# A change to a kernel

A Trainium2 kernel in Tile for eight cores. Each change is traced through the code before it is run; then its result is given, and at the end why.

## The inputs

From the reference program:

~~~python
kernel_name = 'mk_adaln_d1_jaxref_r8_ee359a'
~~~

The reference program's inputs, by name, type and shape, before any split over the cores:

~~~text
L0_attn_x: bfloat16 [4, 256, 512]
L0_attn_Wq: bfloat16 [512, 512]
L0_attn_Wk: bfloat16 [512, 128]
L0_attn_Wv: bfloat16 [512, 128]
L0_attn_Wo: bfloat16 [512, 512]
L0_ffn_w12: bfloat16 [1024, 512]
L0_ffn_b12: bfloat16 [1024]
L0_ffn_w3: bfloat16 [512, 512]
L0_ffn_b3: bfloat16 [512]
L0_c: bfloat16 [4, 512]
L0_wmod: bfloat16 [512, 3072]
~~~

## The kernel

This version passes the check below.

~~~python
import numpy as np
import ml_dtypes
import concourse.bass as bass
from concourse import mybir
from concourse.libnrt import (
    TRN2_NUM_CORES_PER_NODE,
    PhysicalAddress,
    get_dma_mask_from_physical,
    logical_to_physical_core_id,
)
A = mybir.ActivationFunctionType
O = mybir.AluOpType
BF = mybir.dt.bfloat16
F32 = mybir.dt.float32
CORES = ("core_a", "core_b", "hbm")
GROUPS = [list(range(8))]
def input_shard_spec():
    return {
        "L0_attn_x": (("core_a", "core_b"), None, None),
        "L0_ffn_w12": (CORES, None),
        "L0_ffn_w3": (CORES, None),
        "L0_wmod": (None, CORES),
    }
def _consts():
    inv = 1.0 / 10000.0 ** (np.arange(0, 16, 2) / 16.0)
    rot = np.zeros((128, 128), np.float32)
    for j in range(4):
        b = 32 * j
        for r in range(8):
            for a, c in ((r, r), (r + 24, r), (r + 8, r + 8), (r + 16, r + 8),
                         (r + 8, r + 16), (r + 16, r + 16), (r, r + 24), (r + 24, r + 24)):
                rot[b + a, b + c] = 1.0
    perm = np.zeros((2, 128, 256), np.float32)
    rest = np.zeros((2, 128, 256 + 128 + 128), np.float32)
    for h in range(2):
        order = [np.arange(64) + 64 * blk for blk in (h, 1 - h, 3 - h, 2 + h)]
        t0 = np.concatenate(order[:2])
        t1 = np.concatenate(order[2:])
        tok = np.concatenate([t0, t1])
        ang = tok[None, :] * inv[:, None]
        cos, sin = np.cos(ang), np.sin(ang)
        rest[h, :, 0:256] = np.tile(np.concatenate([cos, cos, sin, -sin], 0), (4, 1))
        for k, t in enumerate((t0, t1)):
            perm[h, t - 128 * k, 128 * k + np.arange(128)] = 1.0
            rest[h, :, 256 + 64 * k:320 + 64 * k] = t[:, None] <= t[None, :64]
        rest[h, :, 384:512] = rot
    return perm.astype(ml_dtypes.bfloat16), rest.astype(ml_dtypes.bfloat16)
def kernel(tc, ins, outs):
    E = mybir.EngineType
    with (
        tc.sbuf_pool(name="sb", bufs=1) as sb,
        tc.psum_pool(name="ps", bufs=1) as ps,
        tc.manual_schedule(engines={E.PE, E.Activation, E.DVE, E.Pool, E.SP}),
    ):
        _body(tc, ins, outs, sb, ps)
def _body(tc, ins, outs, sb, ps):
    nc = tc.nc
    E = mybir.EngineType
    pe, dve, act, pool, sp = nc.tensor, nc.vector, nc.scalar, nc.gpsimd, nc.sync
    ins = {k: v[tuple(slice(None) for _ in v.shape)] for k, v in ins.items()}
    x, out = ins["L0_attn_x"], outs[0][:, :, :]
    cperm, crest = _consts()
    cperm = nc.inline_tensor(cperm, name="adaln_perm")
    crest = nc.inline_tensor(crest, name="adaln_rest")
    def T(name, shape, dt=BF, **kw):
        return sb.tile(shape, dt, name=name, **kw)
    def S(name, dt=F32):
        return ps.tile([128, 2, 512 if dt is F32 else 1024], dt, tag="S", bufs=2, name=name)
    def OB(name, shape, dt=F32):
        return ps.tile(list(shape), dt, tag="o", bufs=2, name=name)
    def TB(name, shape, dt=F32):
        return ps.tile(list(shape), dt, tag="t", bufs=2, name=name)
    ones = T("ones", [128, 512])
    onef = T("onef", [128, 1], F32)
    eps = T("eps", [128, 1], F32)
    vz = T("vz", [128, 2, 8, 48])
    oz = T("oz", [128, 48])
    every = T("every", [128, 7, 512])
    ident = T("ident", [128, 128])
    sel = T("sel", [8, 8, 128])
    c16 = T("c16", [16, 128])
    wm = T("wm", [128, 4, 384])
    xt = [T(f"x{k}", [128, 512]) for k in range(2)]
    pmt = T("pmt", [128, 256])
    cst = T("cst", [128, 512])
    wk = T("wk", [128, 4, 128])
    wv = T("wv", [128, 4, 128])
    wq = [T(f"wq{s}", [128, 4, 256]) for s in range(2)]
    wo = T("wo", [128, 4, 512])
    w12s = T("w12s", [128, 512])
    w3s = T("w3s", [64, 512])
    b12 = T("b12", [1, 1024])
    b3 = T("b3", [1, 512])
    kp = "(c p) f -> p c f"
    wmd = ins["L0_wmod"].rearrange(kp, p=128)
    wqd = ins["L0_attn_Wq"].rearrange(kp, p=128)
    sp.dma_start(out=xt[0][:], in_=x[0, 0:128, :])
    sp.dma_start(out=xt[1][:], in_=x[0, 128:256, :])
    pool.dma_start(out=c16[:], in_=ins["L0_c"].rearrange("b (c p) -> (b c) p", p=128))
    sp.dma_start(out=wm[:, 0:2], in_=wmd[:, 0:2])
    sp.dma_start(out=wm[:, 2:4], in_=wmd[:, 2:4])
    pid = sp.partition_id()
    h01 = pid % 2
    sp.dma_start(out=pmt[:], in_=cperm[bass.ds(h01, 1), :, :].rearrange("o p f -> (o p) f"))
    sp.dma_start(out=wq[0][:], in_=wqd[:, :, 0:256])
    act.preload_act_table(A.Silu)
    rope = cst[:, 0:256]
    mask = [cst[:, 256:320], cst[:, 320:384]]
    rotP = cst[:, 384:512]
    perm = [pmt[:, 0:128], pmt[:, 128:256]]
    dve.memset(ones[:].bitcast(mybir.dt.int32), 0x3F803F80)
    dve.memset(vz[:].bitcast(F32), 0.0)
    dve.memset(oz[:].bitcast(F32), 0.0)
    dve.memset(oz[:, 16:32], 1.0)
    pool.affine_select(out=ident[:], in_=ones[:, 0:128], pattern=[[-1, 128]], compare_op=O.is_equal,
                       fill=0.0, base=0, channel_multiplier=1)
    pool.dma_start(out=wk[:], in_=ins["L0_attn_Wk"].rearrange(kp, p=128))
    pool.memset(eps[:], 1e-5)
    pool.memset(onef[:], 1.0)
    b3g = T("b3g", [128, 512])
    row0 = T("row0", [128, 128])
    pool.memset(b3g[:].bitcast(F32), 0.0)
    pool.memset(row0[:].bitcast(F32), 0.0)
    pool.memset(row0[0:1, :], 1.0)
    pool.memset(every[:].bitcast(F32), 0.0)
    dve.tensor_copy(sel[:], ident[0:8, 0:8].unsqueeze(2).to_broadcast([8, 8, 128]))
    early = S("early")
    def warm(n, cols=512):
        for _ in range(n):
            pe.matmul(early[:, 0, 0:cols], ones[:, 0:128], ones[:, 0:cols], start=True, stop=True)
    warm(5)
    sc16 = T("sc16", [16, 128])
    sct = T("sct", [128, 4, 4])
    act.activation(sc16[:], c16[:], A.Silu)
    act.preload_act_table_set("natural_log_exp_and_others")
    warm(1)
    pct = TB("pct", (128, 16), BF)
    pe.transpose(pct[:], sc16[:], ident[0:16, 0:16])
    mv = [T(f"mv{k}", [128, 2], F32) for k in range(3)]
    rs = [T(f"rs{k}", [128, 1], F32) for k in range(3)]
    rs01 = T("rs01", [128, 2], F32)
    hn = [[T(f"hn{k}{b}", [128, 256]) for b in range(2)] for k in range(2)]
    xc = [T(f"xc{k}", [128, 256], F32) for k in range(2)]
    def stats(k, srcs):
        st = T(f"st{k}", [128, len(srcs), 6], F32)
        for i, src in enumerate(srcs):
            dve.bn_stats(st[:, i, :], src)
        dve.bn_aggr(mv[k][:], st[:].rearrange("p n s -> p (n s)"))
    st = T("st", [128, 2, 6], F32)
    mv01 = T("mv01", [128, 2, 2], F32)
    dve.bn_stats(st[:, 0, :], xt[0][:])
    dve.bn_stats(st[:, 1, :], xt[1][:])
    dve.bn_aggr(mv01[:, 0, :], st[:, 0, :])
    dve.tensor_copy(sct[:], pct[:].rearrange("p (b c) -> p c b", b=4))
    dve.bn_aggr(mv01[:, 1, :], st[:, 1, :])
    for k in range(2):
        dve.tensor_scalar(xc[k][:], xt[k][:, 256:512], mv01[:, k, 0:1], None, op0=O.subtract)
    warm(1)
    warm(1, 128)
    pm = TB("pm", (128, 3, 4))
    def pm_mm(k):
        for j in range(3):
            pe.matmul(pm[:, j, :], wm[:, k, 128 * j:128 * (j + 1)], sct[:, k, :], start=k == 0 and j == 0, stop=k == 3,
                      skip_group_check=True)
    pm_mm(0)
    pm_mm(1)
    pm_mm(2)
    pm_mm(3)
    warm(1)
    warm(1, 256)
    wk2 = T("wk2", [128, 4, 8, 2, 16])
    wk5 = wk[:].rearrange("p c (g d) -> p c g d", g=8)
    msend = T("msend", [128, 8, 3], F32)
    dve.tensor_copy(msend[:].rearrange("p (b h) j -> p b h j", h=2),
                    pm[:].rearrange("p j b -> p b j").unsqueeze(2).to_broadcast([128, 4, 2, 3]))
    dve.tensor_copy(cst[0:1, 0:1], msend[0:1, 0, 0:1])
    act.activation(rs01[:], mv01[:, :, 1], A.Ln, bias=eps[:, 0:1])
    act.activation(rs01[:], rs01[:], A.Exp, scale=-0.5)
    for k in range(2):
        dve.tensor_scalar(hn[k][0][:], xt[k][:, 0:256], mv01[:, k, 0:1], rs01[:, k:k + 1], op0=O.subtract, op1=O.mult)
    act.activation(hn[0][1][:], xc[0][:], A.Copy, scale=rs01[:, 0:1])
    dve.tensor_scalar(hn[1][1][:, 0:128], xc[1][:, 0:128], rs01[:, 1:2], None, op0=O.mult)
    act.activation(hn[1][1][:, 128:256], xc[1][:, 128:256], A.Copy, scale=rs01[:, 1:2])
    sp.dma_start(out=cst[:], in_=crest[bass.ds(h01, 1), :, :].rearrange("o p f -> (o p) f"))
    sp.dma_start(out=wq[1][:], in_=wqd[:, :, 256:512])
    sp.dma_start(out=wv[:], in_=ins["L0_attn_Wv"].rearrange(kp, p=128))
    sp.dma_start(out=w12s[:], in_=ins["L0_ffn_w12"])
    sp.dma_start(out=w3s[:], in_=ins["L0_ffn_w3"])
    wod = ins["L0_attn_Wo"].rearrange("(s a i d) f -> s i a d f", s=2, a=8, i=2, d=16)
    for s in range(2):
        for i in range(2):
            sp.dma_start(out=wo[:, 2 * s + i, :], in_=wod[s, i])
    sp.dma_start(out=b12[:], in_=ins["L0_ffn_b12"].unsqueeze(0))
    sp.dma_start(out=b3[:], in_=ins["L0_ffn_b3"].unsqueeze(0))
    modr = T("modr", [128, 8, 3], F32)
    with tc.collective(replica_groups=GROUPS, shared_outs=[modr[:]], sems=1) as cc:
        (recv,) = cc.sems
        inc = cc.remote_dma_broadcast_einops(modr[:], msend[:], remote_sem=recv, rearrange="R p S f -> S p R f")
        pool.tensor_copy(wk2[:], wk5.unsqueeze(3).to_broadcast([128, 4, 8, 2, 16]))
        cc.wait_inc(recv, inc, acquire=[modr[:]])
    mod = modr[:].rearrange("p r j -> p (r j)")
    sa, ca, ga, sb_, cb, gb = (mod[:, 4 * i:4 * i + 4] for i in range(6))
    wq2 = T("wq2", [128, 4, 2, 4, 4, 2, 16])
    wq6 = [w[:].rearrange("p c (j i d) -> p c i j d", j=4, i=4) for w in wq]
    wkd = wk2[:].rearrange("p c (s j) a d -> p c s (j a d)", s=2)
    wqd_ = wq2[:].rearrange("p c s i j a d -> p c s i (j a d)")
    def dupq(eng, c, s):
        eng.tensor_copy(wq2[:, c, s], wq6[s][:, c].unsqueeze(3).to_broadcast([128, 4, 4, 2, 16]))
    forder = (0, 2, 1, 3)
    phT = [OB("phT", (128, 2, 256), BF) for _ in range(2)]
    phf = [phT[f // 2][:, f % 2, :] for f in range(4)]
    for fs in ((0, 1), (2, 3)):
        for k in range(2):
            for f in fs:
                pe.transpose(phf[f][:, 128 * k:128 * (k + 1)], hn[k][f // 2][:, 128 * (f % 2):128 * (f % 2) + 128],
                             perm[k])
    warm(1, 256)
    ca1 = T("ca1", [128, 4], F32)
    hT = T("hT", [128, 4, 256])
    dve.tensor_scalar(ca1[:], ca, 1.0, None, op0=O.add)
    cb1 = T("cb1", [128, 4], F32)
    sg = T("sg", [128, 2, 4], F32)
    ab = T("ab", [128, 2, 4], F32)
    gc = T("gc", [128, 8])
    gT = T("gT", [8, 128])
    gbc = []
    gab = mod.rearrange("p (k f) -> p k f", f=4)[:, 2:6:3, :]
    def mod_h(eng, f, t=slice(0, 256)):
        if eng is act:
            act.activation(hT[:, f, t], phf[f][:, t], A.Identity, scale=ca1[:, f:f + 1], bias=sa[:, f:f + 1])
        else:
            dve.tensor_scalar(hT[:, f, t], phf[f][:, t], ca1[:, f:f + 1], sa[:, f:f + 1], op0=O.mult, op1=O.add)
    def gate_rows(n, where):
        pg = where("pg", (128, 512))
        for f in range(4):
            pe.matmul(pg[:, 128 * f:128 * (f + 1)], sel[:, 4 * n + f, :], gT[:], start=True, stop=True)
        g = T(f"gbc{n}", [128, 512])
        gbc.append(g)
        return lambda eng: (eng.copy if eng is act else eng.tensor_copy)(g[:], pg[:])
    mod_h(dve, 0)
    mod_h(act, 2)
    mod_h(dve, 1)
    mod_h(act, 3)
    dve.tensor_scalar(sg[:], gab, 0.0, 0.5, op0=O.is_ge, op1=O.subtract)
    dupq(pool, 1, 0)
    dupq(dve, 0, 0)
    dve.tensor_tensor(ab[:], gab, sg[:], op=O.mult)
    dupq(dve, 2, 0)
    dve.scalar_tensor_tensor(gc[:].rearrange("p (k f) -> p k f", k=2), ab[:], 0.125, sg[:], op0=O.max, op1=O.mult)
    dupq(pool, 3, 0)
    pool.tensor_scalar(cb1[:], cb, 1.0, None, op0=O.add)
    kcs = T("kcs", [128, 2, 256])
    krT = T("krT", [128, 2, 256])
    qT = [T(f"qT{s}", [128, 4, 128]) for s in range(2)]
    qown = hT[:].rearrange("p c (k t) -> p c k t", k=2)[:, :, :, 0:64]
    rq = rope.rearrange("p (k t) -> p k t", k=2)[:, :, 0:64].unsqueeze(1).to_broadcast([128, 2, 2, 64])
    pk = [None, None]
    pq = [[None, None], [None, None]]
    zorder = (0, 1, 2, 3)
    def k_mm(s):
        pk[s] = OB("pk", (128, 256))
        for n, c in enumerate(forder):
            pe.matmul(pk[s][:], wkd[:, c, s], hT[:, c, :], start=n == 0, stop=n == 3)
    def k_rope(s):
        dve.tensor_tensor(kcs[:, s, :], pk[s][:], rope, op=O.mult)
    def k_rot(s):
        pr = OB("pr", (128, 256))
        pe.matmul(pr[:], rotP, kcs[:, s, :], start=True, stop=True)
        if s:
            dve.tensor_copy(krT[:, s, :], pr[:])
        else:
            act.copy(krT[:, s, :], pr[:])
    def q_mm(s, b, ap):
        for i in range(2):
            for n, c in enumerate(forder):
                pe.matmul(ap[:, 128 * i:128 * i + 128].rearrange("p (k t) -> p k t", k=2), wqd_[:, c, s, 2 * b + i],
                          qown[:, c], start=n == 0, stop=n == 3)
        pq[s][b] = ap
    def q_rope(s, b):
        dve.tensor_tensor(qT[s][:, 2 * b:2 * b + 2, :].rearrange("p i (k t) -> p i k t", k=2),
                          pq[s][b].rearrange("p (i k t) -> p i k t", i=2, k=2), rq, op=O.mult)
    k_mm(0)
    k_rope(0)
    pqa = S("pqa")
    q_mm(0, 0, pqa[:, 0, 0:256])
    q_rope(0, 0)
    q_mm(0, 1, early[:, 1, 0:256])
    q_rope(0, 1)
    k_rot(0)
    pgt = TB("pgt", (8, 128), BF)
    pe.transpose(pgt[:], gc[:], ident[:])
    dve.tensor_scalar(gT[:], pgt[:], 4.0, None, op0=O.mult)
    k_mm(1)
    dupq(dve, 2, 1)
    dupq(dve, 3, 1)
    k_rope(1)
    gdram = nc.dram_tensor("gate_row", (512,), BF)[:]
    sp.dma_start(out=gdram.rearrange("(f p) -> f p", f=4), in_=gT[4:8, :])
    gbc1 = (T("gbc1", [128, 512]))
    sp.dma_start(out=gbc1[:], in_=gdram.unsqueeze(0).to_broadcast([128, 512]))
    et = {}
    oT = T("oT", [128, 2, 256])
    lnl = T("lnl", [128, 2, 256], F32)
    def scores0(u):
        s, j0 = divmod(2 * u, 4)
        t0 = S("t0")
        for d in range(2):
            j = j0 + d
            r = slice(32 * j, 32 * j + 32)
            pe.matmul(t0[:, d, :], krT[r, s, 0:128], qT[s][r], start=True, stop=True, tile_position=(32 * j, 0))
        e0 = T("e0", [128, 8, 128], bufs=4)
        act.activation(e0[:].rearrange("p (d i) t -> p d (i t)", d=2), t0[:], A.Exp, scale=0.25)
        et[u] = [e0]
    def scores1(u):
        s, j0 = divmod(2 * u, 4)
        t1 = [TB("t1", (128, 256)) for _ in range(2)]
        for d in range(2):
            j = j0 + d
            r = slice(32 * j, 32 * j + 32)
            pe.matmul(t1[d][:], krT[r, s, 128:256], qT[s][r, :, 64:128], start=True, stop=True,
                      tile_position=(32 * j, 0))
        e1 = T("e1", [128, 8, 64], bufs=4)
        for d in range(2):
            act.activation(e1[:, 4 * d:4 * d + 4, :].rearrange("p i t -> p (i t)"), t1[d][:], A.Exp, scale=0.25)
        et[u].append(e1)
    def mask0(u, eng=dve):
        e0 = et[u][0]
        eng.tensor_tensor(e0[:, :, 0:64], e0[:, :, 0:64], mask[0].unsqueeze(1).to_broadcast([128, 8, 64]), op=O.mult)
    def mask1(u, eng=dve):
        e1 = et[u][1]
        eng.tensor_tensor(e1[:], e1[:], mask[1].unsqueeze(1).to_broadcast([128, 8, 64]), op=O.mult)
    def pvs(s, kts=(0, 1), ws=(0, 1)):
        for kt in kts:
            for w in ws:
                for hh in range(2):
                    z = slice(16 - 16 * hh, 48 - 16 * hh)
                    for j in range(4):
                        ek = et[2 * s + j // 2][kt]
                        o = oL[s][w][32 * j:32 * j + 32, :].rearrange("p (i q) -> p i q", i=2)
                        i0 = 4 * (j % 2) + 2 * hh
                        lhsT = oz[:, z] if w else vz[:, kt, 4 * s + j, z]
                        pe.matmul(o[:, :, 64:128] if kt else o, lhsT, ek[:, i0:i0 + 2, :],
                                  start=kt == 0 and hh == 0 and (s == 1 or w == 0), stop=kt == 1 and hh == 1,
                                  tile_position=(0, 32 * j), skip_group_check=True)
    def log_sum(s):
        act.activation(lnl[:, s, :], oL[s][1], A.Ln)
    def norm(s):
        rl = T("rl", [128, 256], F32, bufs=2)
        for i in range(2):
            c = slice(128 * i, 128 * i + 128)
            act.activation(rl[:, c], lnl[:, s, c], A.Exp, scale=-1.0)
            dve.tensor_tensor(oT[:, s, c], oL[s][0][:, c], rl[:, c], op=O.mult)
    def check_sq(s):
        pool.tensor_tensor(sq[:, s, :], lnl[:, s, :], lnl[:, s, :], op=O.mult)
    def check_exp(s):
        act.activation(sq[:, s, :], sq[:, s, :], A.Exp, scale=0.022, accum_out=okc[:, s:s + 1])
    wog = T("wog", [128, 4, 512])
    w3g = T("w3g", [128, 4, 512])
    bcol = T("bcol", [128, 8], F32)
    for c in range(2):
        dupq(pool, c, 1)
    scores0(0)
    scores1(0)
    pq1 = [OB("pq1", (128, 256)), None]
    q_mm(1, 0, pq1[0][:])
    q_rope(1, 0)
    k_rot(1)
    scores0(1)
    mask0(0, pool)
    pq1[1] = S("pq1")
    q_mm(1, 1, pq1[1][:, 0, 0:256])
    q_rope(1, 1)
    scores1(1)
    mask1(0, pool)
    gate_rows(0, OB)(dve)
    scores0(2)
    pv = OB("pv", (128, 2, 128))
    for k in range(2):
        for c in range(4):
            pe.matmul(pv[:, k, :], hT[:, c, 128 * k:128 * (k + 1)], wv[:, c, :], start=c == 0, stop=c == 3)
    scores1(2)
    scores0(3)
    mask0(1)
    mask1(1)
    dve.tensor_copy(vz[:, :, :, 16:32], pv[:].rearrange("p k (g d) -> p k g d", g=8))
    mask0(2)
    pw = OB("pw", (128, 768), BF)
    for c in range(4):
        pe.transpose(pw[:, 128 * c:128 * (c + 1)], w12s[:, 128 * c:128 * (c + 1)], ident[:])
    for c in range(4):
        pe.transpose(pw[:, 512 + 64 * c:512 + 64 * (c + 1)], w3s[:, 128 * c:128 * (c + 1)], ident[0:64, 0:64])
    for c in range(2):
        pool.tensor_tensor(wog[:, c, :], wo[:, c, :], gbc[0][:], op=O.mult)
    wsend = T("wsend", [128, 768])
    dve.tensor_copy(wsend[:], pw[:])
    wall = T("wall", [128, 8, 768])
    gather = tc.collective(replica_groups=GROUPS, shared_outs=[wall[:]], sems=1)
    gcc = gather.__enter__()
    wsent = gcc.remote_dma_broadcast_einops(wall[:], wsend[:], remote_sem=gcc.sems[0], repeat="R p f -> S p R f")
    w12T = wall[:, :, 0:512].rearrange("p r (c m) -> p r c m", c=4)
    w3T = wall[:, :, 512:768].rearrange("p r (c n) -> p r c n", c=4)
    for c in range(2, 3):
        pool.tensor_tensor(wog[:, c, :], wo[:, c, :], gbc[0][:], op=O.mult)
    def w3_gate(eng, c):
        eng.tensor_tensor(w3g[:, c, :].rearrange("p (r n) -> p r n", r=8), w3T[:, :, c, :],
                          gbc1[:].rearrange("p (r n) -> p r n", r=8), op=O.mult)
    oLt = [OB("oL", (128, 2, 256)) for _ in range(2)]
    oL = [[oLt[0][:, 0, :], oLt[0][:, 1, :]], [oLt[1][:, 0, :], S("l1")[:, 0, 0:256]]]
    mask1(2)
    scores1(3)
    pvs(0)
    px = [TB("px", (128, 256)) for _ in range(2)]
    def x_mm(px):
        for b in range(2):
            pe.matmul(px[b][0:64, :], perm[0][:, 0:64], xt[0][:, 256 * b:256 * (b + 1)], start=True, stop=False,
                      skip_group_check=True)
            pe.matmul(px[b][64:128, :], perm[1][:, 0:64], xt[1][:, 256 * b:256 * (b + 1)], start=True, stop=False,
                      skip_group_check=True)
    def wo_mm(px, c, stop=False, bs=(0, 1)):
        for b in bs:
            pe.matmul(px[b][:], oT[:, c // 2, 128 * (c % 2):128 * (c % 2) + 128], wog[:, c, 256 * b:256 * (b + 1)],
                      start=False, stop=stop, skip_group_check=True)
    okc = T("okc", [128, 2], F32)
    bad = T("bad", [1, 1], mybir.dt.int32)
    sq = T("sq", [128, 2, 256], F32)
    pc = []
    def check_sum():
        pc.append(OB("pc", (1, 1)))
        for s in range(2):
            pe.matmul(pc[0][:], okc[:, s:s + 1], onef[:], start=s == 0, stop=s == 1)
    def check_flag():
        dve.tensor_scalar(bad[:], pc[0][:], 3.7e32, 0.0, op0=O.is_le, op1=O.is_equal)
        return nc.values_load(bad[0:1, 0:1], engines=[E.PE, E.Activation, E.DVE], min_val=0, max_val=1)
    mask0(3)
    mask1(3)
    dve.tensor_tensor(wog[:, 3, :], wo[:, 3, :], gbc[0][:], op=O.mult)
    dve.tensor_tensor(b3g[0:1, :], b3[:], gbc1[0:1, :], op=O.mult)
    pvs(1, (0,))
    log_sum(0)
    pvs(1, (1,), (1,))
    norm(0)
    check_sq(0)
    log_sum(1)
    pvs(1, (1,), (0,))
    x_mm(px)
    wo_mm(px, 0)
    wo_mm(px, 1)
    norm(1)
    check_exp(0)
    check_sq(1)
    check_exp(1)
    for b in range(2):
        wo_mm(px, 2, bs=(b,))
        wo_mm(px, 3, True, bs=(b,))
    gcc.wait_inc(gcc.sems[0], wsent, acquire=[wall[:]])
    gather.__exit__(None, None, None)
    for c in range(3):
        w3_gate(pool, c)
    def safe_attention():
        pmx = TB("pmx", (128, 128), BF)
        nm = T("nm", [128, 256], F32)
        pe.transpose(pmx[:], cst[:, 256:384], ident[:])
        dve.memset(nm[0:64, 128:256], -1e30)
        dve.memset(nm[64:128, 0:128], 0.0)
        dve.tensor_scalar(nm[0:64, 0:128], pmx[0:64, :], 1.0, 1e30, op0=O.subtract, op1=O.mult)
        dve.tensor_scalar(nm[64:128, 128:256], pmx[64:128, :], 1.0, 1e30, op0=O.subtract, op1=O.mult)
        on = T("on", [128, 2, 2, 4, 2, 16])
        for h in range(32):
            s, j, hh, ii = h // 16, h // 4 % 4, h // 2 % 2, h % 2
            r = slice(32 * j, 32 * j + 32)
            p = S("psafe")
            pe.matmul(p[:, 0, 0:256], qT[s][r, h % 4, :], krT[r, s, :], start=True, stop=True,
                      tile_position=(32 * j, 0))
            sm = T("sm", [128, 256], F32, bufs=2)
            mx = T("mx", [128, 1], F32, bufs=2)
            ls = T("ls", [128, 1], F32, bufs=2)
            es = T("es", [128, 256], bufs=2)
            eT = T("eT", [128, 2, 128], bufs=2)
            dve.tensor_tensor(sm[:], p[:, 0, 0:256], nm[:], op=O.add)
            dve.reduce_max(mx[:], sm[:], axis=mybir.AxisListType.X)
            dve.tensor_scalar(mx[:], mx[:], -0.25, None, op0=O.mult)
            act.activation(es[:], sm[:], A.Exp, scale=0.25, bias=mx[:, 0:1], accum_out=ls[:])
            pT = TB("pT", (128, 2, 128), BF)
            for kt in range(2):
                pe.transpose(pT[:, kt, :], es[:, 128 * kt:128 * kt + 128], ident[:])
            dve.tensor_copy(eT[:], pT[:])
            po = OB("po", (128, 16))
            for kt in range(2):
                pe.matmul(po[:], eT[:, kt, :], vz[:, kt, 4 * s + j, 16:32], start=kt == 0, stop=kt == 1)
            dve.reciprocal(ls[:], ls[:])
            dve.tensor_scalar(on[:, s, ii, j, hh, :], po[:], ls[:, 0:1], None, op0=O.mult)
        for s in range(2):
            for ii in range(2):
                pT = TB("pT", (128, 2, 128), BF)
                pe.transpose(pT[:, 0, :], on[:, s, ii].rearrange("p j h d -> p (j h d)"), ident[:])
                dve.tensor_copy(oT[:, s, 128 * ii:128 * ii + 128], pT[:, 0, :])
    res = T("res", [128, 512])
    def rest(px, guarded):
        pz0 = S("pz")
        pza = S("pz")
        def warm2(n, cols=512):
            for _ in range(n):
                pe.matmul(pz0[:, 0, 0:cols], ones[:, 0:128], ones[:, 0:cols], start=True, stop=True)
        warm2(1)
        flag = None
        if guarded:
            check_sum()
            pb = OB("pb", (128, 16), BF)
            for r in range(8):
                pe.transpose(pb[:, 2 * r:2 * r + 1], b12[0:1, 128 * r:128 * (r + 1)], ident[0:1, 0:1])
        warm2(4)
        h2 = T("h2", [128, 512])
        stats(2, [px[b][:] for b in range(2)])
        act.activation(rs[2][:], mv[2][:, 1:2], A.Ln, bias=eps[:, 0:1])
        act.activation(rs[2][:], rs[2][:], A.Exp, scale=-0.5)
        h2T = T("h2T", [128, 4, 128])
        if guarded:
            flag = check_flag()
            dve.tensor_copy(bcol[:], pb[:, 0:16:2])
        act.preload_act_table(A.Silu)
        for b in range(2):
            dve.tensor_scalar(h2[:, 256 * b:256 * b + 256], px[b][:], mv[2][:, 0:1], rs[2][:, 0:1], op0=O.subtract,
                              op1=O.mult)
        ph2 = OB("ph2", (128, 2, 128), BF)
        pf2 = [ph2[:, 0, :], ph2[:, 1, :], OB("ph2", (128, 128), BF)[:], pza[:, 0, 0:64].bitcast(BF)]
        def z_mm(u, i, cs=range(4)):
            for c in cs:
                pe.matmul(pz[u][i], w12T[:, u + 4 * i, c, :], h2T[:, c, :], start=c == 0, stop=c == 3,
                          skip_group_check=True)
        for b in range(2):
            for f in (2 * b, 2 * b + 1):
                pe.transpose(pf2[f], h2[:, 128 * f:128 * (f + 1)], ident[:])
            pe.matmul(px[b][:], row0[:], b3g[:, 256 * b:256 * b + 256], start=False, stop=False,
                      skip_group_check=True)
        for f in zorder:
            if f == 3:
                act.activation(h2T[:, f, :], pf2[f], A.Identity, scale=cb1[:, f:f + 1], bias=sb_[:, f:f + 1])
            else:
                dve.tensor_scalar(h2T[:, f, :], pf2[f], cb1[:, f:f + 1], sb_[:, f:f + 1], op0=O.mult, op1=O.add)
        if guarded:
            w3_gate(dve, 3)
        x4T = T("x4T", [128, 4, 128])
        sil = [T(f"sil{u}", [128, 128], F32) for u in range(4)]
        def silu(u):
            act.activation(sil[u][:], pz[u][0], A.Silu, bias=bcol[:, u:u + 1])
        def x4(u):
            dve.scalar_tensor_tensor(x4T[:, u, :], pz[u][1], bcol[:, u + 4:u + 5], sil[u][:], op0=O.add, op1=O.mult)
        def w3_mm(u, b):
            pe.matmul(px[b][:], x4T[:, u, :], w3g[:, u, 256 * b:256 * b + 256], start=False, stop=u == 3,
                      skip_group_check=True)
        pz = [[pz0[:, i, 0:128] for i in range(2)], [OB("pz", (128, 128))[:] for _ in range(2)]]
        for c in range(2):
            z_mm(0, 0, (c,))
            z_mm(0, 1, (c,))
        z_mm(1, 0, (0, 1))
        for c in range(2, 4):
            z_mm(0, 0, (c,))
            z_mm(0, 1, (c,))
        silu(0)
        x4(0)
        z_mm(1, 0, (2, 3))
        silu(1)
        z_mm(1, 1)
        x4(1)
        pz += [[pza[:, 0, 0:128], OB("pz", (128, 128))[:]], [pza[:, 1, 0:128], OB("pz", (128, 128))[:]]]
        z_mm(2, 0)
        z_mm(3, 0)
        silu(2)
        silu(3)
        z_mm(2, 1)
        x4(2)
        z_mm(3, 1)
        x4(3)
        for u, b in ((0, 0), (1, 0), (0, 1), (2, 0), (1, 1), (3, 0), (2, 1), (3, 1)):
            w3_mm(u, b)
        dve.tensor_copy(res[:, 0:256], px[0][:])
        act.copy(res[:, 256:512], px[1][:])
        return flag
    flag = rest(px, True)
    with tc.If(flag > 0):
        safe_attention()
        px = [TB("px", (128, 256)) for _ in range(2)]
        x_mm(px)
        for c in range(4):
            wo_mm(px, c, c == 3)
        rest(px, False)
    pieces = [slice(0, 32), slice(32, 64), slice(64, 96), slice(96, 128)]
    with tc.collective(replica_groups=GROUPS, shared_outs=[every[:]], sems=len(pieces)) as cc:
        recv = cc.sems
        for arm in tc.SwitchCoreId([E.Pool], n=2 * TRN2_NUM_CORES_PER_NODE):
            rank = arm.logical % 8
            root = logical_to_physical_core_id(arm.logical - rank, arm.node_id_4, trn_type="TRN2")
            if rank:
                pa = PhysicalAddress.from_phys(root)
                mask_e = get_dma_mask_from_physical(arm.pa.phys, root)
                for n, p in enumerate(pieces):
                    cc.remote_dma(every[p, rank - 1, :], res[p, :], remote_sem=recv[n], pid=pa.pnc,
                                  routing_id=pa.rid, dma_engine_mask=mask_e)
            else:
                cc.wait_entry_barrier(synchronizes=[])
                total = 0
                for r in range(1, 8):
                    src = logical_to_physical_core_id(arm.logical + r, arm.node_id_4, trn_type="TRN2")
                    total += bin(get_dma_mask_from_physical(src, root)).count("1")
                for n, p in enumerate(pieces):
                    cc.wait_inc(recv[n], total, acquire=[every[p]])
    sp.dma_start(out=out[0, 0:64, :], in_=res[0:64, :])
    sp.dma_start(out=out[0, 192:256, :], in_=res[64:128, :])
    def store(eng, odd, n):
        p = pieces[n]
        row = p.start + (64 if odd else (128 if p.start >= 64 else 0))
        eng.dma_start(out=out[0 if odd else 1:4, row:row + p.stop - p.start, :].rearrange("b p f -> p b f"),
                      in_=every[p, 0 if odd else 1:7:2, :])
    store(act, True, 0)
    store(pool, False, 0)
    store(sp, True, 1)
    store(pool, False, 1)
    store(act, True, 2)
    store(pool, False, 2)
    store(sp, True, 3)
    store(act, False, 3)
~~~

## The check

Each version is built for the chip and then run in the instruction-level simulator with its race detector on. The run must end, and the outputs must be finite and agree with the reference within bounds. A version can fail by a data race, a semaphore race, a deadlock, NaN or inf, wrong values, a read of memory that it has not written, or a refusal by the build. The simulator fills memory that was never written with NaN and refuses most reads of bytes that still belong to an earlier tile. Tile gives a tile its slot at its first write; tiles of one tag take their slots in the order in which the code first writes them, while other ready work may be reordered; a deadlock over slots is found when the kernel is built. The race detector takes semaphore waits and drains, with what follows from them, as order. Queue order serves between TensorE's matmuls and transposes, except in the row-tile case below; on another engine it does not order a compute instruction's write after an earlier compute instruction's read, whatever the distance. It also counts as data races, when nothing orders them, two engines on one PSUM bank and 32-partition quadrant, reads included; two matmuls from different row tiles of one tiling mode into one bank and quadrant; and two Pool instructions in which different Q7 cores both read or both write the same 16 partitions, the cores being counted from each operand's start partition. A wait on an engine's compute instruction covers its earlier compute instructions. Most reads of SBUF or PSUM bytes last written under another tensor's name are refused, padding included.

## Change 1, to the kernel above

~~~diff
--- before.py
+++ after.py
@@ -208,7 +208,8 @@
         eng.tensor_copy(wq2[:, c, s], wq6[s][:, c].unsqueeze(3).to_broadcast([128, 4, 4, 2, 16]))
     forder = (0, 2, 1, 3)
     phT = [OB("phT", (128, 2, 256), BF) for _ in range(2)]
-    phf = [phT[f // 2][:, f % 2, :] for f in range(4)]
+    ph3 = TB("ph3", (128, 256), BF)
+    phf = [phT[0][:, 0, :], phT[0][:, 1, :], phT[1][:, 0, :], ph3[:]]
     for fs in ((0, 1), (2, 3)):
         for k in range(2):
             for f in fs:
@@ -240,13 +241,10 @@
     mod_h(dve, 0)
     mod_h(act, 2)
     mod_h(dve, 1)
-    mod_h(act, 3)
-    dve.tensor_scalar(sg[:], gab, 0.0, 0.5, op0=O.is_ge, op1=O.subtract)
+    mod_h(dve, 3)
     dupq(pool, 1, 0)
     dupq(dve, 0, 0)
-    dve.tensor_tensor(ab[:], gab, sg[:], op=O.mult)
-    dupq(dve, 2, 0)
-    dve.scalar_tensor_tensor(gc[:].rearrange("p (k f) -> p k f", k=2), ab[:], 0.125, sg[:], op0=O.max, op1=O.mult)
+    act.copy(wq2[:, 2, 0], wq6[0][:, 2].unsqueeze(3).to_broadcast([128, 4, 4, 2, 16]))
     dupq(pool, 3, 0)
     pool.tensor_scalar(cb1[:], cb, 1.0, None, op0=O.add)
     kcs = T("kcs", [128, 2, 256])
@@ -270,8 +268,8 @@
             dve.tensor_copy(krT[:, s, :], pr[:])
         else:
             act.copy(krT[:, s, :], pr[:])
-    def q_mm(s, b, ap):
-        for i in range(2):
+    def q_mm(s, b, ap, parts=(0, 1)):
+        for i in parts:
             for n, c in enumerate(forder):
                 pe.matmul(ap[:, 128 * i:128 * i + 128].rearrange("p (k t) -> p k t", k=2), wqd_[:, c, s, 2 * b + i],
                           qown[:, c], start=n == 0, stop=n == 3)
@@ -284,20 +282,17 @@
     pqa = S("pqa")
     q_mm(0, 0, pqa[:, 0, 0:256])
     q_rope(0, 0)
-    q_mm(0, 1, early[:, 1, 0:256])
+    q_mm(0, 1, early[:, 1, 0:256], (0,))
+    k_rot(0)
+    q_mm(0, 1, early[:, 1, 0:256], (1,))
+    dve.tensor_scalar(sg[:], gab, 0.0, 0.5, op0=O.is_ge, op1=O.subtract)
     q_rope(0, 1)
-    k_rot(0)
-    pgt = TB("pgt", (8, 128), BF)
-    pe.transpose(pgt[:], gc[:], ident[:])
-    dve.tensor_scalar(gT[:], pgt[:], 4.0, None, op0=O.mult)
+    dve.tensor_tensor(ab[:], gab, sg[:], op=O.mult)
+    dupq(dve, 2, 1)
+    dve.scalar_tensor_tensor(gc[:].rearrange("p (k f) -> p k f", k=2), ab[:], 0.125, sg[:], op0=O.max, op1=O.mult)
     k_mm(1)
-    dupq(dve, 2, 1)
     dupq(dve, 3, 1)
     k_rope(1)
-    gdram = nc.dram_tensor("gate_row", (512,), BF)[:]
-    sp.dma_start(out=gdram.rearrange("(f p) -> f p", f=4), in_=gT[4:8, :])
-    gbc1 = (T("gbc1", [128, 512]))
-    sp.dma_start(out=gbc1[:], in_=gdram.unsqueeze(0).to_broadcast([128, 512]))
     et = {}
     oT = T("oT", [128, 2, 256])
     lnl = T("lnl", [128, 2, 256], F32)
@@ -313,15 +308,14 @@
         et[u] = [e0]
     def scores1(u):
         s, j0 = divmod(2 * u, 4)
-        t1 = [TB("t1", (128, 256)) for _ in range(2)]
+        t1 = TB("t1", (128, 2, 256))
         for d in range(2):
             j = j0 + d
             r = slice(32 * j, 32 * j + 32)
-            pe.matmul(t1[d][:], krT[r, s, 128:256], qT[s][r, :, 64:128], start=True, stop=True,
+            pe.matmul(t1[:, d, :], krT[r, s, 128:256], qT[s][r, :, 64:128], start=True, stop=True,
                       tile_position=(32 * j, 0))
         e1 = T("e1", [128, 8, 64], bufs=4)
-        for d in range(2):
-            act.activation(e1[:, 4 * d:4 * d + 4, :].rearrange("p i t -> p (i t)"), t1[d][:], A.Exp, scale=0.25)
+        act.activation(e1[:].rearrange("p (d i) t -> p d (i t)", d=2), t1[:], A.Exp, scale=0.25)
         et[u].append(e1)
     def mask0(u, eng=dve):
         e0 = et[u][0]
@@ -361,6 +355,13 @@
         dupq(pool, c, 1)
     scores0(0)
     scores1(0)
+    pgt = TB("pgt", (8, 128), BF)
+    pe.transpose(pgt[:], gc[:], ident[:])
+    dve.tensor_scalar(gT[:], pgt[:], 4.0, None, op0=O.mult)
+    gdram = nc.dram_tensor("gate_row", (512,), BF)[:]
+    sp.dma_start(out=gdram.rearrange("(f p) -> f p", f=4), in_=gT[4:8, :])
+    gbc1 = (T("gbc1", [128, 512]))
+    sp.dma_start(out=gbc1[:], in_=gdram.unsqueeze(0).to_broadcast([128, 512]))
     pq1 = [OB("pq1", (128, 256)), None]
     q_mm(1, 0, pq1[0][:])
     q_rope(1, 0)
~~~

### Trace

1. The hunks, in order.
 - h1: `ph3 = TB("ph3", (128, 256), BF)`; `phf[3]` moves from phT[1] to a tile of tag "t".
 - h2: `mod_h` for f=3 moves from act to dve; the sg, ab and gc instructions leave; the copy into wq2[:, 2, 0] moves from dve to act.
 - h3: `q_mm` gains `parts`.
 - h4: `q_mm(0, 1)` is split around `k_rot(0)`; sg, ab and gc return here on dve; pgt, gT, gdram and gbc1 leave; `dupq(dve, 2, 1)` is placed before gc.
 - h5: in `scores1`, t1 becomes one tile (128, 2, 256) F32 of tag "t" in place of two (128, 256) tiles; one Exp in place of two.
 - h6: pgt, gT, the gdram bounce and gbc1 reappear after `scores1(0)`.

2. h1, tag "t", bufs=2. First writes in code order, up to px, are now: pct, pm, ph3, t1(u=0), pgt, t1(u=1), t1(u=2), t1(u=3), px[0], px[1]. Could ph3 block? It needs pct released, and pct's only reader is `dve.tensor_copy(sct[:], pct[:]...)`, long before. t1(u=0) needs pm released, by the `msend` copy. pgt needs ph3 released, by `mod_h(dve, 3)`, which precedes `k_mm(0)` in use. t1(u=1) needs t1(u=0) or pgt released, by the Exp of u=0 or by the dve instruction that writes gT. px[0] and px[1] need the Exps of u=2 and u=3. Each waits only on earlier work, so there is no cycle.

3. ph3 contents. The transposes for f=3 write `phf[3][:, 0:128]` (k=0) and `phf[3][:, 128:256]` (k=1), all 256 bf16 columns, 512 bytes of a bank. `mod_h(dve, 3)` reads `phf[f][:, slice(0,256)]`, all written under the name ph3. The other half of phT[1] is now unwritten; does anything read it? Only phf[2] = `phT[1][:, 0, :]` is read. Closed.

4. Bank sharing in h1 and h2. phT[0] (f=0, 1) is read by dve only, phT[1] (f=2) by act only, ph3 by dve only. No two readers on different engines share a bank. Previously act read both f=2 and f=3 in one bank, which is also one engine.

5. The act copy: `act.copy(wq2[:, 2, 0], wq6[0][:, 2].unsqueeze(3).to_broadcast([128, 4, 4, 2, 16]))`. It is an SBUF-to-SBUF bf16 copy of 512 elements per partition. The Trainium skill lists a plain copy among ScalarE's operations. The input pattern is the same as the one that dve and pool take in `dupq`, and the output is contiguous. wq[0] is written by its sp DMA before. The bytes of wq2[:, 2, 0] have no other writer, and `k_mm` does not read them; `q_mm(0, 0)` does, and Tile's tracking of that write supplies the wait. Whether the builder limits ACT patterns any more narrowly is not shown; nothing printed refuses it.

6. h3 and h4, `parts`. First call `q_mm(0, 1, early[:, 1, 0:256], (0,))`: i=0 writes columns 0..127 over c = 0, 2, 1, 3, with start at n=0 and stop at n=3. Second call, `(1,)`: columns 128..255. Does the second start clear something still needed? Start clears bits, not data, and group 0 is complete by then, so columns 0..127 keep their sums. Between them, `k_rot(0)` writes pr in an "o" tile, another bank. `q_rope(0, 1)` reads `pq[0][1]` after both. Closed.

7. `k_rot(0)` needs `kcs[:, 0, :]` from `k_rope(0)` on dve, before `q_rope(0, 0)`. The "o" order begins phT, phT, pk(0), pr(0), pk(1): pk(0) and pr(0) take the slots of the two phT tiles, freed by `mod_h` for f = 0, 1 and 2, and pk(1) takes pk(0)'s, freed by `k_rope(0)`. No cycle. Tag "S": early, pqa, then t0(u=0), after `q_rope(0, 0)` has freed pqa and `q_rope(0, 1)` has freed early. The order holds.

8. sg, ab and gc on dve. sg is written before ab, ab before gc, gc before `pe.transpose(pgt[:], gc[:], ident[:])`, which now stands after `scores1(0)`. gT follows on dve; its first readers are the gdram DMA just below and `gate_rows(0, OB)(dve)`, which comes after h6. gbc1's first readers are the `b3g` multiply and `w3_gate`, both later than h6. All names are defined before use.

9. h5, the addresses. `t1 = TB("t1", (128, 2, 256))` is 2 × 256 × 4 = 2048 bytes per partition, exactly one 2 KiB PSUM bank. The d=0 half is bytes 0..1023 and the d=1 half bytes 1024..2047 of that same bank. For comparison, `scores0` uses `S("t0")`, [128, 2, 512] F32, so its two halves lie in two banks, and the old `scores1` had two tiles, one bank each.

10. h5, the writers. For u=0: s=0, j0=0. d=0 gives j=0, r = 0:32, `tile_position=(32 * j, 0)` = (0, 0). d=1 gives j=1, r = 32:64, position (32, 0). Both outputs cover 128 partitions, so all four quadrants of the one bank. For u=1: j0=2, positions (64, 0) and (96, 0). For u=3: s=1, j0=2, positions (64, 0) and (96, 0) again. In every trip the pair comes from two different row tiles of one mode (32 rows by 128 columns).

11. Is anything between the two matmuls of a pair an order? The loop body holds only `pe.matmul(t1[:, d, :], krT[r, s, 128:256], qT[s][r, :, 64:128], ...)`, twice back to back. No other engine touches t1 in between; the Exp comes after both. The Trainium skill (PSUM page) states that different row tiles cannot access one PSUM bank at the same time, that software must synchronise them, and that two such writes into one bank and quadrant raise the collision error. Disjoint columns do not help: the rule goes by bank and quadrant. Tile gives two TensorE instructions queue order only, and the check says queue order does not serve across row tiles. This suspicion does not close.

12. Accumulate bits in the same pair: d=1's start clears the bank's bits after d=0 is a finished single-matmul group, so the values alone would be right if serialised. The fault is thus the missing order, not a wrong sum.

13. The single Exp: `e1[:].rearrange("p (d i) t -> p d (i t)", d=2)` is [128, 2, 256] and t1 is [128, 2, 256]. Shapes agree, and d maps to e1 rows 4d..4d+3 as before. Only act reads that bank. Closed.

14. Weighing. Slots, names, `parts`, the engine moves and the gate reordering all close. The pair in `scores1` meets the stated race rule at u=0, on every schedule, since both matmuls sit side by side in the PE queue with no wait between them. No build refusal or slot deadlock shows ahead of it. The forecast is a data race, a PSUM bank conflict between row tiles (0, 0) and (32, 0) in t1.

Verdict before the run: it fails with a data race (chance of passing: 4 in 100).

### Result

The version failed with a data race.

~~~text
concourse.bass_interp.WorkerRaceCondition: Worker process crashed during simulation: 1 (exit code 1), 2 (exit code 1), 3 (exit code 1), 4 (exit code 1), 5 (exit code 1), 6 (exit code 1), 7 (exit code 1), 8 (exit code 1)
Worker 1 raised bass_rust.PsumBankConflict: PSUM bank conflict (core 0): PE WRITE(t1_316) and the earlier PE WRITE(t1_316) both use PSUM bank 5, partitions 0-31, and nothing orders them: the earlier instruction is PE instruction #120 and engine PE is only synchronized with PE instructions through #106. PSUM collision: two Tensor Engine matmuls from different row tiles (stationary operands at SBUF partitions 0 and 32, tiling mode 32x128) write the same PSUM bank quadrant (partitions 0-127 and 0-127) without ordering. The PE array runs different row tiles of one tiling mode concurrently; on trn2 [cut]
Prior Instruction I-317 :  PE Matmult out=[dt.float32@t1_316_set:[[512, 128], [1, 256]]] in=[dt.bfloat16@qT0_263_set+64:[[512, 32], [128, 4], [1, 64]], dt.bfloat16@krT_262_set+128:[[512, 32], [1, 128]]] start_tensor_calc=True stop_tensor_calc=True tile_size=(32, 128) tile_position=(0, 0) ldweights=False  layer=timed_kernel
Current Instruction I-318 :  PE Matmult out=[dt.float32@t1_316_set+256:[[512, 128], [1, 256]]] in=[dt.bfloat16@qT0_263_set+16448:[[512, 32], [128, 4], [1, 64]], dt.bfloat16@krT_262_set+16512:[[512, 32], [1, 128]]] start_tensor_calc=True stop_tensor_calc=True tile_size=(32, 128) tile_position=(32, 0) ldweights=False  update:S[PE_88]+=2 layer=timed_kernel
Prior Instruction Traceback:
File "kernel.py", line 55, in kernel
_body(tc, ins, outs, sb, ps)
File "kernel.py", line 357, in _body
scores1(0)
File "kernel.py", line 315, in scores1
pe.matmul(t1[:, d, :], krT[r, s, 128:256], qT[s][r, :, 64:128], start=True, stop=True,
~~~

## Trying a fix

Steps 9 to 11 found this. I-317 and I-318 are the d=0 and d=1 matmuls of `scores1(0)`, from partitions 0 and 32, both in bank 5 of t1_316. The repair must give each row tile its own bank; a tag "S" tile does so and keeps the single Exp.

~~~diff
--- before.py
+++ after.py
@@ -309,12 +309,12 @@
     def scores1(u):
         s, j0 = divmod(2 * u, 4)
-        t1 = TB("t1", (128, 2, 256))
+        t1 = S("t1")
         for d in range(2):
             j = j0 + d
             r = slice(32 * j, 32 * j + 32)
-            pe.matmul(t1[:, d, :], krT[r, s, 128:256], qT[s][r, :, 64:128], start=True, stop=True,
+            pe.matmul(t1[:, d, 0:256], krT[r, s, 128:256], qT[s][r, :, 64:128], start=True, stop=True,
                       tile_position=(32 * j, 0))
         e1 = T("e1", [128, 8, 64], bufs=4)
-        act.activation(e1[:].rearrange("p (d i) t -> p d (i t)", d=2), t1[:], A.Exp, scale=0.25)
+        act.activation(e1[:].rearrange("p (d i) t -> p d (i t)", d=2), t1[:, :, 0:256], A.Exp, scale=0.25)
         et[u].append(e1)
     def mask0(u, eng=dve):
~~~

Index d now selects one of two 2 KiB banks, and the Exp reads only the 256 written columns of each. PSUM still totals eight banks. Tag "S" gains four tiles: t0, t1, t0, pq1, t1, t0, t1, t0, t1, l1 follow pqa, and each predecessor's readers stand earlier in the code, so no slot cycle appears. The main risk is a fault after `scores1(0)` that the stop concealed. Chance of passing: 88 in 100.

The patched version passed the check.

The run confirms that one bank per row tile closes the collision, and no later fault showed; it was not run on a chip. The patch cures the fault and keeps the single Exp. It adds a dependence: t1 now shares tag "S" with t0, so t0 of `scores0(1)` waits for the Exp of `scores0(0)`. Two tiles of tag "t" would also separate the banks, at the cost of the single Exp. Separate banks are not the only repair, as the try's "must" suggests: a semaphore wait that orders the second matmul after the first would also meet the rule.

## Why change 1 failed

Queue order on TensorE does not order writes from different row tiles of one tiling mode, and the Trainium skill's PSUM page leaves that order to software when they share a bank and quadrant. Before the change, two `TB("t1", (128, 256))` tiles were live together and held the two slots of tag "t", hence different banks, so the matmuls needed no order.

A chip would be harmed too. The skill page measured error 1004 for such writes at four or more fp32 columns per matmul; here each has 256.

The trace in hindsight. Steps 9 to 11 decided it, and they hold. In the patched version t1 leaves the "t" order of step 2 and joins tag "S". Step 5 left the builder's ACT limits open; the build completed, which settles that.

To carry over. When PSUM tiles are merged to save an instruction, check whether the matmuls filling them use different row tiles (`tile_position` rows) of one tiling mode: where two of these write the same bank and quadrant and no wait orders them, they collide even on disjoint columns.
